# A change to a kernel

A Trainium2 kernel in raw Bass. Each change is traced through the code before it is run; then its result is given, and at the end why.

## The inputs

The reference program's inputs, by name, type and shape:

~~~text
r_x: int32 [2048, 24]
L0_rec_emb: float32 [24001, 32]
L0_rec_se_w1: float32 [3, 24]
L0_rec_se_w2: float32 [24, 3]
L0_rec_bl_W: float32 [276, 32, 32]
L0_rec_bl_b: float32 [276, 32]
L0_rec_w1: float32 [17664, 64]
L0_rec_b1: float32 [64]
L0_rec_g1: float32 [64]
L0_rec_be1: float32 [64]
L0_rec_w2: float32 [64, 32]
L0_rec_b2: float32 [32]
L0_rec_g2: float32 [32]
L0_rec_be2: float32 [32]
L0_rec_w3: float32 [32, 1]
L0_rec_b3: float32 [1]
~~~

## The kernel

This version passes the check below.

~~~python
from contextlib import ExitStack
import concourse.bass as bass
from concourse import mybir
F32 = mybir.dt.float32
F32R = mybir.dt.float32r
I32 = mybir.dt.int32
ALU = mybir.AluOpType
ACT = mybir.ActivationFunctionType
PARTS = 128
FIELDS_PER_BLOCK = 4
CB = 512
BN_EPS = 1e-5
EV_BLOCKS = 10
NAT_BLOCKS = 4
STACK_SLOTS = 7
Q_SLOTS = 5
Y_SLOTS = 3
W_PIECES = 4
MLP_PIECES = 4
ROWS_AT = (14, 40, 58)
HIDDEN_AT = 62
HIDDEN_APART = 2
GATES_AT = (67, 68, 69)
FIRST_SPLIT_AT = 71
SPLIT_AT = {6: 1, 18: 2, 30: 3, 42: 4, 57: 5}
HIGH_LEAD = 5
def plan_groups(F):
    nb = F // FIELDS_PER_BLOCK
    first = [i * F - i * (i + 1) // 2 for i in range(F)]
    def pair(i, j):
        return first[i] + j - i - 1
    groups, placed, tiles = [], [], 0
    def full_groups(i):
        nonlocal tiles
        for J in range(i // 4 + 1, nb):
            for q in range(4):
                placed.append((pair(i, 4 * J + q), tiles, q, len(groups)))
            groups.append((J, [(i, tiles)], True))
            tiles += 1
    for I in range(nb):
        i0, i1, i2, i3 = range(4 * I, 4 * I + 4)
        full_groups(i0)
        full_groups(i1)
        if I == nb - 2:
            full_groups(i2)
            full_groups(i3)
        x_group = (I, [(i0, tiles), (i1, tiles + 1)], False)
        y_group = (I, [(i1, tiles + 2), (i2, tiles + 3)], False)
        first_tile, tiles = tiles, tiles + 4
        if I < nb - 2:
            x_at = len(groups)
            groups.append(x_group)
            full_groups(i2)
            y_at = len(groups)
            groups.append(y_group)
            full_groups(i3)
        elif I == nb - 2:
            x_at, y_at = len(groups), len(groups) + 1
            groups += [x_group, y_group]
        else:
            y_at, x_at = len(groups), len(groups) + 1
            groups += [y_group, x_group]
        for q, j in ((1, i1), (2, i2), (3, i3)):
            placed.append((pair(i0, j), first_tile, q, x_at))
        placed.append((pair(i1, i3), first_tile + 1, 0, x_at))
        placed.append((pair(i1, i2), first_tile + 2, 2, y_at))
        placed.append((pair(i2, i3), first_tile + 3, 3, y_at))
    return groups, placed, tiles
def lay_out(F, E, bl_W, bl_b, w1, se_w1, se_w2, b1, g1, be1, w2, b2, g2, be2, w3, b3):
    import numpy as np
    groups, placed, tiles = plan_groups(F)
    M1, M2 = w1.shape[1], w3.shape[0]
    R = se_w1.shape[0]
    pair_weights = np.zeros((E, 4 * tiles, E), bl_W.dtype)
    mlp_weights = np.zeros((4, E, len(groups), 2, M1), w1.dtype)
    biases = np.zeros((4, E, len(groups)), bl_b.dtype)
    w1_of_pair = w1.reshape(2, -1, E, M1)
    for p, tile, q, g in placed:
        pair_weights[:, 4 * tile + q, :] = bl_W[p]
        mlp_weights[q, :, g, :, :] = w1_of_pair[:, p].transpose(1, 0, 2)
        biases[q, :, g] = bl_b[p]
    pair_weights = pair_weights.reshape(E, W_PIECES, -1).transpose(1, 0, 2)
    down = np.repeat(se_w1.T.reshape(-1, 4, R).transpose(1, 0, 2), E, axis=0)
    up = np.zeros((4, E, F * E), se_w2.dtype)
    up[:, 0:R, :] = np.repeat(se_w2.T, E, axis=1)
    vectors1 = np.tile(np.stack([b1, g1, be1], axis=1), (2, 1))
    second = np.zeros((2, M1, 2, M2), w2.dtype)
    third = np.zeros((4, M2, 4), w3.dtype)
    for half in range(2):
        second[half, :, half, :] = w2
    for n in range(4):
        third[n, :, n] = w3[:, 0]
    vectors2 = np.tile(np.stack([b2, g2, be2, np.full_like(b2, b3[0])], axis=1), (2, 1))
    return {"pair_weights": pair_weights.reshape(PARTS, -1), "mlp_weights": mlp_weights.reshape(PARTS, -1),
            "biases": biases.reshape(PARTS, -1), "down": down.reshape(PARTS, -1), "up": up.reshape(PARTS, -1),
            "vectors1": vectors1, "vectors2": vectors2,
            "second": second.reshape(PARTS, -1), "third": third.reshape(PARTS, -1)}
def build(nc, x, emb, pair_weights, mlp_weights, biases, down, up, vectors1, vectors2, second, third, out):
    B, F = x.shape
    rows, E = emb.shape
    vocab = (rows - 1) // F
    M1, M2 = second.shape[0] // 2, second.shape[1] // 2
    NB = F // FIELDS_PER_BLOCK
    R = down.shape[1] // NB
    NCH = B // CB
    TB = CB // PARTS
    assert E * FIELDS_PER_BLOCK == PARTS and M1 == 64 and M2 == 32 and B == 4 * CB
    groups, _, NT = plan_groups(F)
    NG = len(groups)
    NPAIR = NB // 2
    users = sorted({i for _, parts, _ in groups for i, _ in parts})
    NU = len(users)
    first_of_field = {i: min(g for g, (_, parts, _) in enumerate(groups) if i in [a for a, _ in parts]) for i in users}
    last_of_field = {i: max(g for g, (_, parts, _) in enumerate(groups) if i in [a for a, _ in parts]) for i in users}
    last_full_of_block = {J: max([g for g, (b, _, f) in enumerate(groups) if b == J and f], default=None)
                          for J in range(NB)}
    last_of_block = {J: max(g for g, (b, _, _) in enumerate(groups) if b == J) for J in range(NB)}
    plain_steps = [("group", g) for g in range(NG)]
    full_steps = []
    for g in range(NG):
        full_steps += [("rows", k) for k in range(NPAIR) if ROWS_AT[k] == g]
        full_steps += [("gates", k) for k in range(NPAIR) if GATES_AT[k] == g]
        full_steps.append(("group", g))
    assert len(full_steps) % Y_SLOTS == 0 and NG % Y_SLOTS == 0
    steps = [(n, kind, k) for n in range(NCH) for kind, k in (full_steps if n < NCH - 1 else plain_steps)]
    def field_at(i, n):
        at = n * NU + users.index(i)
        return at, at % STACK_SLOTS
    def stack_landed(i, n):
        at, _ = field_at(i, n)
        return (at // STACK_SLOTS + 1) * 64
    def field_before(i, n):
        at, _ = field_at(i, n)
        return None if at < STACK_SLOTS else (users[(at - STACK_SLOTS) % NU], (at - STACK_SLOTS) // NU)
    def ev_slot(J, n):
        return (n * NB + J) % EV_BLOCKS
    def block_before(J, n):
        m = n * NB + J - EV_BLOCKS
        return None if m < 0 else (m % NB, m // NB)
    with ExitStack() as ctx:
        def sb(name, shape, dt=F32):
            return ctx.enter_context(nc.sbuf_tensor(name, shape, dt))
        def ps(name, shape, dt=F32):
            return ctx.enter_context(nc.psum_tensor(name, shape, dt))
        def sem(name):
            return ctx.enter_context(nc.semaphore(name))
        pairW = sb("pairW", [PARTS, NT * PARTS], F32R)
        mlpW = sb("mlpW", [PARTS, NG, 2, M1])
        pair_bias = sb("pair_bias", [PARTS, NG])
        gate_down = sb("gate_down", [PARTS, NB, R])
        gate_up = sb("gate_up", [PARTS, F * E], F32R)
        ident = sb("ident", [PARTS, PARTS])
        w2s = sb("w2s", [PARTS, 2 * M2])
        w3s = sb("w3s", [PARTS, 4])
        vec1 = sb("vec1", [PARTS, 3])
        vec2 = sb("vec2", [2 * M2, 4])
        b3s = vec2[0:4, 3:4]
        EV = sb("EV", [PARTS, EV_BLOCKS, 2, CB])
        Q = sb("Q", [PARTS, Q_SLOTS, 2, CB])
        HL = sb("HL", [PARTS, 2, 2, 2, CB], F32R)
        stack = sb("stack", [PARTS, STACK_SLOTS, 2, CB], F32R)
        nat = sb("nat", [PARTS, NAT_BLOCKS, TB, PARTS])
        a_stack = sb("a_stack", [PARTS, CB], F32R)
        H = sb("H", [PARTS, 2, CB])
        xs = sb("xs", [PARTS, B // PARTS, F], I32)
        field_base = sb("field_base", [PARTS, F], I32)
        stats1 = sb("stats1", [PARTS, 4 * 6])
        stats2 = sb("stats2", [2 * M2, NCH * 6])
        bn = sb("bn", [PARTS, 2, 8])
        WP = NT * PARTS // W_PIECES
        w_low = EV[:, 6:9, :, :].rearrange("p j s b -> p (j s b)")[:, 0:WP]
        w_high = Q[:].rearrange("p k s b -> p (k s b)")[:, 0:WP].bitcast(F32R)
        up_raw = EV[:, 9, :, :].rearrange("p s b -> p (s b)")[:, 0:F * E]
        act1 = HL[:, 0, 0, :, :].bitcast(F32)
        act2 = HL[:, 0, 1, 0, :].bitcast(F32)
        lin2 = HL[0:2 * M2, 1, 0, :, :].bitcast(F32)
        probs = HL[0:4, 1, 1, 0, :].bitcast(F32)
        Y = [ps(f"Y{k}", [PARTS, 2, CB]) for k in range(Y_SLOTS)]
        sums = [ps(f"sums{k}", [PARTS, CB]) for k in range(2)]
        def acc(n):
            return sums[n % 2]
        def hidden_even(n):
            return sums[n % 2][0:R, :]
        def hidden_odd(n):
            return sums[n % 2][PARTS // 2:PARTS // 2 + R, :]
        def z_of(n):
            return EV[0:R, ev_slot(0, n), 1, :]
        def half_sums(n):
            return EV[0:M1, ev_slot(NB - 1, n), 1, :]
        def h_of(n):
            return H[(n % 2) * M1:(n % 2 + 1) * M1, n // 2, :]
        x_in, base_done, idx_done = sem("x_in"), sem("base_done"), sem("idx_done")
        ident_clear, ident_done, a_clear = sem("ident_clear"), sem("ident_done"), sem("a_clear")
        up_in, hi_up, up_ready = sem("up_in"), sem("hi_up"), sem("up_ready")
        w_in, hi_w, lo_w, pairW_in = sem("w_in"), sem("hi_w"), sem("lo_w"), [sem(f"pairW_in{c}") for c in range(W_PIECES)]
        down_in, bias_in, vectors_in = sem("down_in"), sem("bias_in"), sem("vectors_in")
        mlpW_in = [sem(f"mlpW_in{c}") for c in range(MLP_PIECES)]
        gathered = [sem(f"gathered{k}") for k in range(NAT_BLOCKS)]
        t_done, en_ready, vn_ready = sem("t_done"), sem("en_ready"), sem("vn_ready")
        z_done, z_even, z_summed = sem("z_done"), sem("z_even"), sem("z_summed")
        a_high, a_ready, a_split, b_done = sem("a_high"), sem("a_ready"), sem("a_split"), sem("b_done")
        hi_ready, lo_ready = sem("hi_ready"), sem("lo_ready")
        stack_in = [sem(f"stack_in{s}") for s in range(STACK_SLOTS)]
        swapped = [sem(f"swapped{J}") for J in range(NB)]
        y_done, q_done, q_free = sem("y_done"), sem("q_done"), sem("q_free")
        halves_moved, h_ready, stats_taken = sem("halves_moved"), sem("h_ready"), sem("stats_taken")
        stat1, sd1, norm1, act1_done = sem("stat1"), sem("sd1"), sem("norm1"), sem("act1_done")
        lin2_done, lin2_ready = sem("lin2_done"), sem("lin2_ready")
        stat2, sd2, norm2, act2_done = sem("stat2"), sem("sd2"), sem("norm2"), sem("act2_done")
        out_lin, prob_done, stored = sem("out_lin"), sem("prob_done"), sem("stored")
        GATHERS = 16 * FIELDS_PER_BLOCK * TB
        def gathered_through(J, n):
            return ((n * NB + J) // NAT_BLOCKS + 1) * GATHERS
        def nat_slot(J, n):
            return (n * NB + J) % NAT_BLOCKS
        mlp_groups = [range(c * NG // MLP_PIECES, (c + 1) * NG // MLP_PIECES) for c in range(MLP_PIECES)]
        block = ctx.enter_context(nc.Block())
        @block.sync
        def _(sp):
            sp.dma_start(xs[:], x.rearrange("(t p) f -> p t f", p=PARTS)).then_inc(x_in, 16)
            sp.dma_start(w_low, pair_weights).then_inc(w_in, 16)
            sp.dma_start(up_raw, up).then_inc(up_in, 16)
            sp.dma_start(gate_down[:].rearrange("p j r -> p (j r)"), down).then_inc(down_in, 16)
            sp.dma_start(pair_bias[:], biases).then_inc(bias_in, 16)
            def spread_weights(c):
                cols = slice(c * WP, (c + 1) * WP)
                sp.wait_ge(hi_w, 1)
                for q in (0, 1):
                    sp.dma_start(pairW[q * E:(q + 1) * E, cols].bitcast(F32),
                                 w_high[c * E:(c + 1) * E, :].bitcast(F32)).then_inc(pairW_in[c], 16)
                sp.wait_ge(lo_w, 1)
                for q in (2, 3):
                    sp.dma_start(pairW[q * E:(q + 1) * E, cols].bitcast(F32),
                                 w_low[c * E:(c + 1) * E, :]).then_inc(pairW_in[c], 16)
            def load_mlp(c):
                part = slice(mlp_groups[c].start, mlp_groups[c].stop)
                sp.dma_start(mlpW[:, part, :, :].rearrange("p g a m -> p (g a m)"),
                             mlp_weights[:, part.start * 2 * M1:part.stop * 2 * M1]).then_inc(mlpW_in[c], 16)
            for c in range(W_PIECES):
                spread_weights(c)
                load_mlp(c)
            sp.dma_start(vec1[:], vectors1).then_inc(vectors_in, 16)
            sp.dma_start(vec2[:], vectors2).then_inc(vectors_in, 16)
            sp.dma_start(w2s[:], second).then_inc(vectors_in, 16)
            sp.dma_start(w3s[:], third).then_inc(vectors_in, 16)
            def build_stack(i, n):
                I, r = i // 4, i % 4
                at, slot = field_at(i, n)
                sp.wait_ge(lo_ready, n * NB + I + 1)
                if at >= STACK_SLOTS:
                    before, its_chunk = field_before(i, n)
                    sp.wait_ge(y_done, its_chunk * NG + last_of_field[before] + 1)
                for q in range(4):
                    sp.dma_start(stack[q * E:(q + 1) * E, slot, :, :].bitcast(F32),
                                 HL[r * E:(r + 1) * E, I % 2, :, q % 2, :].bitcast(F32)).then_inc(stack_in[slot], 16)
            def swap(J, n):
                sp.wait_ge(lo_ready, n * NB + J + 1)
                if last_full_of_block[J] is not None:
                    sp.wait_ge(q_done, n * NG + last_full_of_block[J] + 1)
                where = ev_slot(J, n)
                sp.dma_start(EV[0:E, where, :, :], EV[3 * E:4 * E, where, :, :]).then_inc(swapped[J], 16)
            low_at = {J: g for g, J in SPLIT_AT.items()}
            for n in range(NCH):
                for i in users[0:4]:
                    build_stack(i, n)
                swap(0, n)
                for g in range(NG):
                    for i in users[4:]:
                        freed = last_of_field[users[users.index(i) - STACK_SLOTS]] + 1 if users.index(i) >= STACK_SLOTS else 0
                        if g == max(low_at[i // 4], freed):
                            build_stack(i, n)
                    for J in range(1, NB):
                        if g == max(low_at[J], last_full_of_block[J] + 1):
                            swap(J, n)
            sp.wait_ge(prob_done, 1)
            sp.dma_start(out.rearrange("(n b) -> n b", b=CB), probs).then_inc(stored, 16)
            sp.wait_ge(stored, 16)
        @block.gpsimd
        def _(pool):
            nc.gpsimd.iota(field_base[:], pattern=[[vocab, F]], base=0, channel_multiplier=0
                           ).then_inc(base_done, 1)
            pool.wait_ge(ident_clear, 1)
            nc.gpsimd.affine_select(out=ident[:], in_=ident[:], compare_op=ALU.not_equal, fill=1.0, base=0,
                                    pattern=[[-1, PARTS]], channel_multiplier=1).then_inc(ident_done, 1)
            pool.wait_ge(base_done, 1)
            pool.wait_ge(x_in, 16)
            nc.gpsimd.tensor_tensor(xs[:], xs[:], field_base[:].unsqueeze(1).to_broadcast([PARTS, B // PARTS, F]),
                                    ALU.add).then_inc(idx_done, 1)
            pool.wait_ge(idx_done, 1)
            for n in range(NCH):
                for J in range(NB):
                    m = n * NB + J - NAT_BLOCKS
                    if m >= 0:
                        pool.wait_ge(t_done, m // 2 + 1)
                    for t in range(TB):
                        for r in range(FIELDS_PER_BLOCK):
                            f = FIELDS_PER_BLOCK * J + r
                            nc.gpsimd.indirect_dma_start(
                                nat[:, nat_slot(J, n), t, r * E:(r + 1) * E], None, emb,
                                bass.IndirectOffsetOnAxis(ap=xs[:, n * TB + t, f:f + 1], axis=0)
                            ).then_inc(gathered[nat_slot(J, n)], 16)
        @block.tensor
        def _(pe):
            def fill_rows(k, slot, n):
                for J in (2 * k, 2 * k + 1):
                    pe.wait_ge(gathered[nat_slot(J, n)], gathered_through(J, n))
                    for t in range(TB):
                        mm = nc.tensor.transpose(Y[slot][:, J % 2, t * PARTS:(t + 1) * PARTS],
                                                 nat[:, nat_slot(J, n), t, :], ident[:])
                mm.then_inc(t_done, 1)
            def gate_hidden(k, n):
                pe.wait_ge(en_ready, n * NPAIR + k + 1)
                if k == 0 and n >= 2:
                    pe.wait_ge(h_ready, n - 1)
                for J, to in ((2 * k, hidden_even(n)), (2 * k + 1, hidden_odd(n))):
                    mm = nc.tensor.matmul(to, gate_down[:, J, :], EV[:, ev_slot(J, n), 0, :],
                                          start=(k == 0), stop=(k == NPAIR - 1))
                if k == NPAIR - 1:
                    mm.then_inc(z_done, 1)
            def fill_gates(k, slot, n):
                if k == 0:
                    pe.wait_ge(a_split, 2 * n + 2)
                for J in (2 * k, 2 * k + 1):
                    mm = nc.tensor.matmul(Y[slot][:, J % 2, :], gate_up[:, J * PARTS:(J + 1) * PARTS], a_stack[:],
                                          start=True, stop=True)
                mm.then_inc(b_done, 1)
            def fill_products(g, slot, n):
                _, parts, _ = groups[g]
                for i, tile in parts:
                    if g == first_of_field[i]:
                        pe.wait_ge(stack_in[field_at(i, n)[1]], stack_landed(i, n))
                    if n == 0:
                        pe.wait_ge(pairW_in[tile * PARTS // WP], 64)
                for s in range(2):
                    for k, (i, tile) in enumerate(parts):
                        mm = nc.tensor.matmul(Y[slot][:, s, :], pairW[:, tile * PARTS:(tile + 1) * PARTS],
                                              stack[:, field_at(i, n)[1], s, :],
                                              start=(k == 0), stop=(k == len(parts) - 1))
                mm.then_inc(y_done, 1)
            def contract(g, n):
                if n == 0 and g in [part.start for part in mlp_groups]:
                    pe.wait_ge(mlpW_in[[part.start for part in mlp_groups].index(g)], 16)
                if g == 0:
                    pe.wait_ge(z_summed, n + 1)
                pe.wait_ge(q_done, n * NG + g + 1)
                where = (n * NG + g) % Q_SLOTS
                for s in range(2):
                    mm = nc.tensor.matmul(acc(n)[s * M1:(s + 1) * M1, :], mlpW[:, g, s, :], Q[:, where, s, :],
                                          start=(g == 0), stop=(g == NG - 1))
                mm.then_inc(q_free, 1)
            def fill(step, slot):
                n, kind, k = step
                if kind == "group":
                    fill_products(k, slot, n)
                elif kind == "rows":
                    fill_rows(k, slot, n + 1)
                else:
                    fill_gates(k, slot, n + 1)
            def wait_taken(step):
                n, kind, k = step
                if kind == "group":
                    pe.wait_ge(q_done, n * NG + k + 1)
                elif kind == "rows":
                    pe.wait_ge(en_ready, (n + 1) * NPAIR + k + 1)
                else:
                    pe.wait_ge(vn_ready, (n + 1) * NPAIR + k + 1)
            pe.wait_ge(ident_done, 1)
            pe.wait_ge(down_in, 16)
            for k in range(NPAIR):
                fill_rows(k, k, 0)
                if k:
                    gate_hidden(k - 1, 0)
            gate_hidden(NPAIR - 1, 0)
            pe.wait_ge(up_ready, 2)
            for k in range(NPAIR):
                fill_gates(k, k, 0)
            for k in range(Y_SLOTS):
                pe.wait_ge(vn_ready, k + 1)
                fill(steps[k], k)
            for c in range(0, len(steps), Y_SLOTS):
                for slot in range(Y_SLOTS):
                    if c + Y_SLOTS + slot < len(steps):
                        wait_taken(steps[c + slot])
                        fill(steps[c + Y_SLOTS + slot], slot)
                for n, kind, k in steps[c:c + Y_SLOTS]:
                    if kind == "group":
                        contract(k, n)
                    elif kind == "rows":
                        gate_hidden(k, n + 1)
            pe.wait_ge(vectors_in, 16 * 4)
            for k in range(2):
                pe.wait_ge(act1_done, k + 1)
                nc.tensor.matmul(Y[k][0:2 * M2, 0, :], w2s[:], act1[:, k, :],
                                 start=True, stop=True).then_inc(lin2_done, 1)
            pe.wait_ge(act2_done, 2)
            nc.tensor.matmul(Y[2][0:4, 0, :], w3s[:], act2, start=True, stop=True).then_inc(out_lin, 1)
        @block.scalar
        def _(act):
            act.wait_ge(w_in, 16)
            nc.scalar.copy(w_high, w_low).then_inc(hi_w, 1)
            act.wait_ge(up_in, 16)
            nc.scalar.copy(gate_up[:], up_raw).then_inc(hi_up, 1)
            def take_rows(k, slot, n):
                act.wait_ge(t_done, n * NPAIR + k + 1)
                for J in (2 * k, 2 * k + 1):
                    if n == 1 and J < 4:
                        for c in range(W_PIECES):
                            act.wait_ge(pairW_in[c], 64)
                        act.wait_ge(up_ready, 2)
                    if block_before(J, n) is not None:
                        old, its_chunk = block_before(J, n)
                        act.wait_ge(q_done, its_chunk * NG + last_of_block[old] + 1)
                        if old == NB - 1:
                            act.wait_ge(h_ready, its_chunk + 1)
                first = ev_slot(2 * k, n)
                nc.scalar.copy(EV[:, first:first + 2, 0, :], Y[slot][:]).then_inc(en_ready, 1)
            def hidden(n):
                act.wait_ge(z_done, n + 1)
                if n == 0:
                    act.wait_ge(a_clear, 1)
                else:
                    act.wait_ge(b_done, n * NPAIR)
                nc.scalar.copy(z_of(n), hidden_even(n)).then_inc(z_even, 1)
                act.wait_ge(z_summed, n + 1)
                for q in range(2):
                    part = nc.scalar.activation(a_stack[q * E:q * E + R, :], z_of(n), ACT.Relu, scale=1.0 / E)
                part.then_inc(a_high, 1)
                act.wait_ge(a_high, n + 1)
                nc.scalar.activation(z_of(n), z_of(n), ACT.Relu, scale=1.0 / E).then_inc(a_ready, 1)
            def high(J, n):
                if J == 0:
                    act.wait_ge(vn_ready, n * NPAIR + 1)
                else:
                    act.wait_ge(vn_ready, n * NPAIR + J // 2 + 1)
                m = n * NB + J - 2
                if m >= 0:
                    for i in users:
                        if i // 4 == m % NB:
                            act.wait_ge(stack_in[field_at(i, m // NB)[1]], stack_landed(i, m // NB))
                nc.scalar.copy(HL[:, J % 2, :, 0, :], EV[:, ev_slot(J, n), :, :]).then_inc(hi_ready, 1)
            def move_halves(n):
                act.wait_ge(q_free, (n + 1) * NG)
                nc.scalar.activation(half_sums(n), acc(n)[M1:2 * M1, :], ACT.Identity, bias=vec1[M1:2 * M1, 0:1]
                                     ).then_inc(halves_moved, 1)
            for k in range(NPAIR):
                take_rows(k, k, 0)
            hidden(0)
            high(0, 0)
            act.wait_ge(vectors_in, 16 * 4)
            for c, (n, kind, k) in enumerate(steps):
                if kind == "rows":
                    take_rows(k, c % Y_SLOTS, n + 1)
                elif kind == "group":
                    for g, J in SPLIT_AT.items():
                        if k == max(0, g - HIGH_LEAD):
                            high(J, n)
                    if n < NCH - 1 and k == HIDDEN_AT:
                        hidden(n + 1)
                    if n < NCH - 1 and k == FIRST_SPLIT_AT:
                        high(0, n + 1)
                    if n and k == 0:
                        move_halves(n - 1)
            move_halves(NCH - 1)
            def take_root(layer, stat, sd, width):
                act.wait_ge(stat, 2)
                nc.scalar.activation(bn[0:width, layer, 3:4], bn[0:width, layer, 2:3], ACT.Sqrt).then_inc(sd, 1)
            take_root(0, stat1, sd1, PARTS)
            act.wait_ge(norm1, 4)
            for k in range(2):
                nc.scalar.activation(act1[:, k, :], H[:, k, :], ACT.Relu,
                                     scale=bn[:, 0, 5:6], bias=bn[:, 0, 7:8]).then_inc(act1_done, 1)
            for k in range(2):
                act.wait_ge(lin2_done, k + 1)
                nc.scalar.activation(lin2[:, k, :], Y[k][0:2 * M2, 0, :], ACT.Identity, bias=vec2[:, 0:1]
                                     ).then_inc(lin2_ready, 1)
            take_root(1, stat2, sd2, 2 * M2)
            act.wait_ge(norm2, 4)
            for k in range(2):
                nc.scalar.activation(act2[k * 2 * M2:(k + 1) * 2 * M2, :], lin2[:, k, :], ACT.Relu,
                                     scale=bn[0:2 * M2, 1, 5:6], bias=bn[0:2 * M2, 1, 7:8]).then_inc(act2_done, 1)
            act.wait_ge(out_lin, 1)
            nc.scalar.activation(probs, Y[2][0:4, 0, :], ACT.Sigmoid, bias=b3s).then_inc(prob_done, 1)
        @block.vector
        def _(dve):
            nc.vector.memset(ident[:], 0.0).then_inc(ident_clear, 1)
            nc.vector.memset(a_stack[:].bitcast(F32), 0.0).then_inc(a_clear, 1)
            dve.wait_ge(hi_w, 1)
            nc.vector.tensor_tensor(w_low.bitcast(F32R), w_low, w_high.bitcast(F32), ALU.subtract).then_inc(lo_w, 1)
            dve.wait_ge(hi_up, 1)
            for q in (1, 3):
                part = gate_up[q * E:(q + 1) * E, :]
                nc.vector.tensor_tensor(part, up_raw[q * E:(q + 1) * E, :], part.bitcast(F32), ALU.subtract
                                        ).then_inc(up_ready, 1)
            def sum_hidden(n):
                dve.wait_ge(z_even, n + 1)
                nc.vector.tensor_tensor(z_of(n), hidden_odd(n), z_of(n), ALU.add).then_inc(z_summed, 1)
            def split_hidden(n):
                dve.wait_ge(a_ready, n + 1)
                for q in (2, 3):
                    nc.vector.tensor_tensor(a_stack[q * E:q * E + R, :], z_of(n),
                                            a_stack[0:R, :].bitcast(F32), ALU.subtract).then_inc(a_split, 1)
            def gate_blocks(k, slot, n):
                dve.wait_ge(b_done, n * NPAIR + k + 1)
                first = ev_slot(2 * k, n)
                nc.vector.scalar_tensor_tensor(out=EV[:, first:first + 2, 1, :], in0=Y[slot][:], scalar=0.0,
                                               in1=EV[:, first:first + 2, 0, :], op0=ALU.max, op1=ALU.mult
                                               ).then_inc(vn_ready, 1)
            def low(J, n):
                dve.wait_ge(hi_ready, n * NB + J + 1)
                nc.vector.tensor_tensor(HL[:, J % 2, :, 1, :], EV[:, ev_slot(J, n), :, :],
                                        HL[:, J % 2, :, 0, :].bitcast(F32), ALU.subtract).then_inc(lo_ready, 1)
            def multiply(g, slot, n):
                J, parts, full = groups[g]
                is_y = not full and parts[0][0] % FIELDS_PER_BLOCK == 1
                if full:
                    dve.wait_ge(vn_ready, n * NPAIR + J // 2 + 1)
                elif not is_y:
                    dve.wait_ge(swapped[J], (n + 1) * 16)
                dve.wait_ge(y_done, n * NG + g + 1)
                at = n * NG + g
                if at >= Q_SLOTS:
                    dve.wait_ge(q_free, at - Q_SLOTS + 1)
                else:
                    for c in range(W_PIECES):
                        dve.wait_ge(pairW_in[c], 64)
                part = slice(2 * E if is_y else 0, PARTS)
                nc.vector.scalar_tensor_tensor(out=Q[part, at % Q_SLOTS, :, :], in0=Y[slot][part],
                                               scalar=pair_bias[part, g:g + 1],
                                               in1=EV[part, ev_slot(J, n), :, :], op0=ALU.add, op1=ALU.mult
                                               ).then_inc(q_done, 1)
            def add_halves(n):
                dve.wait_ge(halves_moved, n + 1)
                nc.vector.tensor_tensor(h_of(n), acc(n)[0:M1, :], half_sums(n), ALU.add).then_inc(h_ready, 1)
            def chunk_stats(n):
                dve.wait_ge(h_ready, n + 1)
                half = slice((n % 2) * M1, (n % 2 + 1) * M1)
                nc.vector.bn_stats(stats1[half, (n // 2) * 6:(n // 2 + 1) * 6], h_of(n)).then_inc(stats_taken, 1)
            sum_hidden(0)
            split_hidden(0)
            for k in range(NPAIR):
                gate_blocks(k, k, 0)
            low(0, 0)
            dve.wait_ge(bias_in, 16)
            for c, (n, kind, k) in enumerate(steps):
                if kind == "gates":
                    gate_blocks(k, c % Y_SLOTS, n + 1)
                elif kind == "group":
                    if k in SPLIT_AT:
                        low(SPLIT_AT[k], n)
                    if n < NCH - 1 and k == HIDDEN_AT:
                        sum_hidden(n + 1)
                    if n < NCH - 1 and k == HIDDEN_AT + HIDDEN_APART:
                        split_hidden(n + 1)
                    if n and k == Y_SLOTS:
                        add_halves(n - 1)
                        chunk_stats(n - 1)
                    multiply(k, c % Y_SLOTS, n)
                    if n < NCH - 1 and k == FIRST_SPLIT_AT:
                        low(0, n + 1)
            add_halves(NCH - 1)
            chunk_stats(NCH - 1)
            dve.wait_ge(vectors_in, 16 * 4)
            for layer, (stat, sd, norm, stats, vec, width) in enumerate((
                    (stat1, sd1, norm1, stats1, vec1, PARTS), (stat2, sd2, norm2, stats2, vec2, 2 * M2))):
                half = width // 2
                if layer == 1:
                    for k in range(2):
                        dve.wait_ge(lin2_ready, k + 1)
                        nc.vector.bn_stats(stats[:, k * 6:(k + 1) * 6], lin2[:, k, :]).then_inc(stats_taken, 1)
                before = (0, NCH + 2)[layer]
                dve.wait_ge(stats_taken, (NCH, NCH + 4)[layer])
                for k in range(2):
                    nc.vector.tensor_copy(stats[k * half:(k + 1) * half, 12:24],
                                          stats[(1 - k) * half:(2 - k) * half, 0:12]).then_inc(stats_taken, 1)
                dve.wait_ge(stats_taken, (NCH + 2, NCH + 6)[layer])
                col = [bn[0:width, layer, k:k + 1] for k in range(8)]
                nc.vector.bn_aggr(bn[0:width, layer, 0:2], stats[:]).then_inc(stat, 1)
                dve.wait_ge(stat, 1)
                nc.vector.tensor_scalar(col[2], col[1], BN_EPS, None, ALU.add).then_inc(stat, 1)
                dve.wait_ge(sd, 1)
                nc.vector.reciprocal(col[4], col[3]).then_inc(norm, 1)
                dve.wait_ge(norm, 1)
                nc.vector.tensor_tensor(col[5], col[4], vec[0:width, 1:2], ALU.mult).then_inc(norm, 1)
                dve.wait_ge(norm, 2)
                nc.vector.tensor_tensor(col[6], col[5], col[0], ALU.mult).then_inc(norm, 1)
                dve.wait_ge(norm, 3)
                nc.vector.tensor_tensor(col[7], vec[0:width, 2:3], col[6], ALU.subtract).then_inc(norm, 1)
_PLACED = ["pair_weights", "mlp_weights", "biases", "down", "up", "vectors1", "vectors2", "second", "third"]
def kernel(**inputs):
    import numpy as np
    import concourse.bacc as bacc
    from concourse.bass_utils import run_bass_kernel_spmd
    nc = bacc.Bacc("TRN2", target_bir_lowering=False, num_devices=1)
    given = {name.removeprefix("L0_rec_"): np.asarray(a) for name, a in inputs.items()}
    F, E = given["r_x"].shape[1], given["emb"].shape[1]
    placed = lay_out(F, E, *[given[n] for n in ("bl_W", "bl_b", "w1", "se_w1", "se_w2", "b1", "g1", "be1",
                                                "w2", "b2", "g2", "be2", "w3", "b3")])
    arrays, args = {}, []
    for name, a in [("x", given["r_x"]), ("emb", given["emb"])] + [(n, placed[n]) for n in _PLACED]:
        a = np.ascontiguousarray(a)
        arrays[f"in_{name}"] = a
        args.append(nc.dram_tensor(f"in_{name}", a.shape, mybir.dt.from_np(a.dtype), kind="ExternalInput").ap())
    out = nc.dram_tensor("out_prob", (arrays["in_x"].shape[0],), F32, kind="ExternalOutput").ap()
    build(nc, *args, out)
    r = run_bass_kernel_spmd(nc, [arrays], core_ids=[0])
    return r.results[0]["out_prob"]
~~~

## The check

Each version is built for the chip and then run in the instruction-level simulator with its race detector on. The run must end, and the outputs must be finite and agree with the reference within bounds. A version can fail by a data race, a semaphore race, a deadlock, NaN or inf, wrong values, a read of memory that it has not written, or a refusal by the build. The simulator fills memory that was never written with NaN and refuses most reads of bytes that still belong to an earlier tile.

## Change 1, to the kernel above

~~~diff
--- before.py
+++ after.py
@@ -4,6 +4,8 @@
 F32 = mybir.dt.float32
 F32R = mybir.dt.float32r
 I32 = mybir.dt.int32
+F16 = mybir.dt.float16
+BF16 = mybir.dt.bfloat16
 ALU = mybir.AluOpType
 ACT = mybir.ActivationFunctionType
 PARTS = 128
@@ -17,11 +19,16 @@
 Y_SLOTS = 3
 W_PIECES = 4
 MLP_PIECES = 4
-ROWS_AT = (14, 40, 58)
-HIDDEN_AT = 62
+PICK = 8
+TABLE_SLOTS = 3
+PART_SLOTS = 2
+HOT_SLOTS = 4
+SPREAD_SLOTS = 2
+ROWS_AT = ((8, 24, 54), (8, 30, 56), (14, 40, 58))
+HIDDEN_AT = (58, 60, 62)
 HIDDEN_APART = 2
-GATES_AT = (67, 68, 69)
-FIRST_SPLIT_AT = 71
+GATES_AT = ((63, 64, 65), (65, 66, 67), (67, 68, 69))
+FIRST_SPLIT_AT = (68, 69, 71)
 SPLIT_AT = {6: 1, 18: 2, 30: 3, 42: 4, 57: 5}
 HIGH_LEAD = 5
 def plan_groups(F):
@@ -116,13 +123,16 @@
                           for J in range(NB)}
     last_of_block = {J: max(g for g, (b, _, _) in enumerate(groups) if b == J) for J in range(NB)}
     plain_steps = [("group", g) for g in range(NG)]
-    full_steps = []
-    for g in range(NG):
-        full_steps += [("rows", k) for k in range(NPAIR) if ROWS_AT[k] == g]
-        full_steps += [("gates", k) for k in range(NPAIR) if GATES_AT[k] == g]
-        full_steps.append(("group", g))
-    assert len(full_steps) % Y_SLOTS == 0 and NG % Y_SLOTS == 0
-    steps = [(n, kind, k) for n in range(NCH) for kind, k in (full_steps if n < NCH - 1 else plain_steps)]
+    def full_steps(n):
+        found = []
+        for g in range(NG):
+            found += [("rows", k) for k in range(NPAIR) if ROWS_AT[n][k] == g]
+            found += [("gates", k) for k in range(NPAIR) if GATES_AT[n][k] == g]
+            found.append(("group", g))
+        assert len(found) % Y_SLOTS == 0
+        return found
+    assert NG % Y_SLOTS == 0
+    steps = [(n, kind, k) for n in range(NCH) for kind, k in (full_steps(n) if n < NCH - 1 else plain_steps)]
     def field_at(i, n):
         at = n * NU + users.index(i)
         return at, at % STACK_SLOTS
@@ -164,6 +174,7 @@
         H = sb("H", [PARTS, 2, CB])
         xs = sb("xs", [PARTS, B // PARTS, F], I32)
         field_base = sb("field_base", [PARTS, F], I32)
+        row_numbers = sb("row_numbers", [PARTS, PICK], I32)
         stats1 = sb("stats1", [PARTS, 4 * 6])
         stats2 = sb("stats2", [2 * M2, NCH * 6])
         bn = sb("bn", [PARTS, 2, 8])
@@ -171,6 +182,25 @@
         w_low = EV[:, 6:9, :, :].rearrange("p j s b -> p (j s b)")[:, 0:WP]
         w_high = Q[:].rearrange("p k s b -> p (k s b)")[:, 0:WP].bitcast(F32R)
         up_raw = EV[:, 9, :, :].rearrange("p s b -> p (s b)")[:, 0:F * E]
+        VP = vocab // PICK
+        TABLE = FIELDS_PER_BLOCK * PICK * E
+        HOT = FIELDS_PER_BLOCK * CB
+        spare_mlp = mlpW[:].rearrange("p g a m -> p (g a m)")[0:VP, NG // MLP_PIECES * 2 * M1:]
+        spare_hl = HL[:].rearrange("p j s k b -> p (j s k b)")
+        spare_q = Q[:].rearrange("p k s b -> p (k s b)")[0:VP, WP:]
+        tables = [spare_mlp[:, k * TABLE:(k + 1) * TABLE] for k in range(TABLE_SLOTS)]
+        rests = [spare_mlp[:, (TABLE_SLOTS + k) * TABLE:(TABLE_SLOTS + k + 1) * TABLE] for k in range(PART_SLOTS)]
+        lows_at = (TABLE_SLOTS + PART_SLOTS) * TABLE
+        lows = [spare_mlp[:, lows_at + k * TABLE // 2:lows_at + (k + 1) * TABLE // 2].bitcast(BF16)
+                for k in range(PART_SLOTS)]
+        hots = [spare_hl[0:VP, k * HOT // 2:(k + 1) * HOT // 2].bitcast(BF16) for k in range(HOT_SLOTS)]
+        spread_x = [spare_q[:, k * HOT // 2:(k + 1) * HOT // 2].bitcast(F16) for k in range(SPREAD_SLOTS)]
+        x_float = H[:, 0, 0:TB * F]
+        x_turned = H[0:F, 1, 0:CB // 2].bitcast(F16)
+        field_pick = H[0:F, 0, TB * F:TB * F + F // 2].bitcast(F16)
+        row_names = H[0:VP, 0, TB * F + F:TB * F + F + PICK]
+        def upper(words):
+            return words.bitcast(BF16).rearrange("p (n two) -> p n two", two=2)[:, :, 1]
         act1 = HL[:, 0, 0, :, :].bitcast(F32)
         act2 = HL[:, 0, 1, 0, :].bitcast(F32)
         lin2 = HL[0:2 * M2, 1, 0, :, :].bitcast(F32)
@@ -190,6 +220,12 @@
         def h_of(n):
             return H[(n % 2) * M1:(n % 2 + 1) * M1, n // 2, :]
         x_in, base_done, idx_done = sem("x_in"), sem("base_done"), sem("idx_done")
+        names_done, names_ready, x_floated, pick_ready = sem("names_done"), sem("names_ready"), sem("x_floated"), sem("pick_ready")
+        x_rows_done, x_turned_ready = sem("x_rows_done"), sem("x_turned_ready")
+        table_in = [sem(f"table_in{k}") for k in range(TABLE_SLOTS)]
+        rest_done, parts_ready = sem("rest_done"), sem("parts_ready")
+        spread_done, spread_ready = sem("spread_done"), sem("spread_ready")
+        hot_ready, hot_used = sem("hot_ready"), sem("hot_used")
         ident_clear, ident_done, a_clear = sem("ident_clear"), sem("ident_done"), sem("a_clear")
         up_in, hi_up, up_ready = sem("up_in"), sem("hi_up"), sem("up_ready")
         w_in, hi_w, lo_w, pairW_in = sem("w_in"), sem("hi_w"), sem("lo_w"), [sem(f"pairW_in{c}") for c in range(W_PIECES)]
@@ -210,16 +246,26 @@
         out_lin, prob_done, stored = sem("out_lin"), sem("prob_done"), sem("stored")
         GATHERS = 16 * FIELDS_PER_BLOCK * TB
         def gathered_through(J, n):
-            return ((n * NB + J) // NAT_BLOCKS + 1) * GATHERS
+            return (((n - 1) * NB + J) // NAT_BLOCKS + 1) * GATHERS
         def nat_slot(J, n):
-            return (n * NB + J) % NAT_BLOCKS
+            return ((n - 1) * NB + J) % NAT_BLOCKS
         mlp_groups = [range(c * NG // MLP_PIECES, (c + 1) * NG // MLP_PIECES) for c in range(MLP_PIECES)]
         block = ctx.enter_context(nc.Block())
         @block.sync
         def _(sp):
             sp.dma_start(xs[:], x.rearrange("(t p) f -> p t f", p=PARTS)).then_inc(x_in, 16)
+            def load_table(J):
+                if J >= TABLE_SLOTS:
+                    sp.wait_ge(hot_used, PICK * (J - TABLE_SLOTS + 1))
+                first = J * FIELDS_PER_BLOCK * vocab
+                sp.dma_start(tables[J % TABLE_SLOTS].rearrange("p (f k) -> p f k", f=FIELDS_PER_BLOCK),
+                             emb[first:first + FIELDS_PER_BLOCK * vocab, :].rearrange(
+                                 "(f p k) e -> p f (k e)", f=FIELDS_PER_BLOCK, p=VP)).then_inc(table_in[J % TABLE_SLOTS], 16)
+            load_table(0)
+            load_table(1)
             sp.dma_start(w_low, pair_weights).then_inc(w_in, 16)
             sp.dma_start(up_raw, up).then_inc(up_in, 16)
+            load_table(2)
             sp.dma_start(gate_down[:].rearrange("p j r -> p (j r)"), down).then_inc(down_in, 16)
             sp.dma_start(pair_bias[:], biases).then_inc(bias_in, 16)
             def spread_weights(c):
@@ -236,8 +282,13 @@
                 part = slice(mlp_groups[c].start, mlp_groups[c].stop)
                 sp.dma_start(mlpW[:, part, :, :].rearrange("p g a m -> p (g a m)"),
                              mlp_weights[:, part.start * 2 * M1:part.stop * 2 * M1]).then_inc(mlpW_in[c], 16)
+            load_mlp(0)
             for c in range(W_PIECES):
+                if c + TABLE_SLOTS < NB:
+                    load_table(c + TABLE_SLOTS)
                 spread_weights(c)
+            sp.wait_ge(hot_used, PICK * NB)
+            for c in range(1, MLP_PIECES):
                 load_mlp(c)
             sp.dma_start(vec1[:], vectors1).then_inc(vectors_in, 16)
             sp.dma_start(vec2[:], vectors2).then_inc(vectors_in, 16)
@@ -277,19 +328,22 @@
             sp.wait_ge(stored, 16)
         @block.gpsimd
         def _(pool):
-            nc.gpsimd.iota(field_base[:], pattern=[[vocab, F]], base=0, channel_multiplier=0
-                           ).then_inc(base_done, 1)
             pool.wait_ge(ident_clear, 1)
             nc.gpsimd.affine_select(out=ident[:], in_=ident[:], compare_op=ALU.not_equal, fill=1.0, base=0,
                                     pattern=[[-1, PARTS]], channel_multiplier=1).then_inc(ident_done, 1)
+            nc.gpsimd.iota(row_numbers[:], pattern=[[1, PICK]], base=0, channel_multiplier=PICK
+                           ).then_inc(names_done, 1)
+            nc.gpsimd.iota(field_base[:], pattern=[[vocab, F]], base=0, channel_multiplier=0
+                           ).then_inc(base_done, 1)
             pool.wait_ge(base_done, 1)
             pool.wait_ge(x_in, 16)
-            nc.gpsimd.tensor_tensor(xs[:], xs[:], field_base[:].unsqueeze(1).to_broadcast([PARTS, B // PARTS, F]),
+            later = xs[:, TB:, :]
+            nc.gpsimd.tensor_tensor(later, later, field_base[:].unsqueeze(1).to_broadcast([PARTS, B // PARTS - TB, F]),
                                     ALU.add).then_inc(idx_done, 1)
             pool.wait_ge(idx_done, 1)
-            for n in range(NCH):
+            for n in range(1, NCH):
                 for J in range(NB):
-                    m = n * NB + J - NAT_BLOCKS
+                    m = (n - 1) * NB + J - NAT_BLOCKS
                     if m >= 0:
                         pool.wait_ge(t_done, m // 2 + 1)
                     for t in range(TB):
@@ -365,10 +419,45 @@
                 else:
                     pe.wait_ge(vn_ready, (n + 1) * NPAIR + k + 1)
             pe.wait_ge(ident_done, 1)
-            pe.wait_ge(down_in, 16)
+            pe.wait_ge(x_floated, 1)
+            for t in range(TB):
+                mm = nc.tensor.transpose(Y[1][0:F, 0, t * PARTS:(t + 1) * PARTS], x_float[:, t * F:(t + 1) * F], ident[:])
+            mm.then_inc(x_rows_done, 1)
+            def spread_rows(u):
+                if u:
+                    pe.wait_ge(spread_ready, u)
+                for k in range(2):
+                    f = 2 * u + k
+                    mm = nc.tensor.matmul(Y[2][0:VP, k, :], field_pick[:, f:f + 1].to_broadcast([F, VP]), x_turned,
+                                          start=True, stop=True)
+                mm.then_inc(spread_done, 1)
+            def pick_rows(J):
+                slot = (J // 2) % 2
+                pe.wait_ge(parts_ready, J + 1)
+                if J == 4:
+                    pe.wait_ge(en_ready, 1)
+                parts = (upper(tables[J % TABLE_SLOTS]), upper(rests[J % PART_SLOTS]), lows[J % PART_SLOTS])
+                for k in range(PICK):
+                    if k % 4 == 0 and J + 1 < NB:
+                        spread_rows(2 * (J + 1) + k // 4)
+                    pe.wait_ge(hot_ready, J * PICK + k + 1)
+                    for a, part in enumerate(parts):
+                        for r in range(FIELDS_PER_BLOCK):
+                            at = (r * PICK + k) * E
+                            mm = nc.tensor.matmul(Y[slot][r * E:(r + 1) * E, J % 2, :], part[:, at:at + E],
+                                                  hots[(J * PICK + k) % HOT_SLOTS][:, r * CB:(r + 1) * CB],
+                                                  start=(k == 0 and a == 0), stop=(k == PICK - 1 and a == len(parts) - 1))
+                    mm.then_inc(hot_used, 1)
+            pe.wait_ge(pick_ready, 1)
+            pe.wait_ge(x_turned_ready, 1)
+            spread_rows(0)
+            spread_rows(1)
             for k in range(NPAIR):
-                fill_rows(k, k, 0)
-                if k:
+                pick_rows(2 * k)
+                pick_rows(2 * k + 1)
+                if k == 0:
+                    pe.wait_ge(down_in, 16)
+                else:
                     gate_hidden(k - 1, 0)
             gate_hidden(NPAIR - 1, 0)
             pe.wait_ge(up_ready, 2)
@@ -396,12 +485,20 @@
             nc.tensor.matmul(Y[2][0:4, 0, :], w3s[:], act2, start=True, stop=True).then_inc(out_lin, 1)
         @block.scalar
         def _(act):
-            act.wait_ge(w_in, 16)
-            nc.scalar.copy(w_high, w_low).then_inc(hi_w, 1)
-            act.wait_ge(up_in, 16)
-            nc.scalar.copy(gate_up[:], up_raw).then_inc(hi_up, 1)
+            act.wait_ge(x_rows_done, 1)
+            nc.scalar.copy(x_turned, Y[1][0:F, 0, :]).then_inc(x_turned_ready, 1)
+            def take_spread(u):
+                J, k = u // 2, u % 2
+                act.wait_ge(spread_done, u + 1)
+                if J >= SPREAD_SLOTS:
+                    act.wait_ge(hot_ready, PICK * (J - SPREAD_SLOTS + 1))
+                nc.scalar.copy(spread_x[J % SPREAD_SLOTS][:, k * 2 * CB:(k + 1) * 2 * CB],
+                               Y[2][0:VP].rearrange("p s b -> p (s b)")).then_inc(spread_ready, 1)
             def take_rows(k, slot, n):
-                act.wait_ge(t_done, n * NPAIR + k + 1)
+                if n == 0:
+                    act.wait_ge(hot_used, 2 * PICK * (k + 1))
+                else:
+                    act.wait_ge(t_done, (n - 1) * NPAIR + k + 1)
                 for J in (2 * k, 2 * k + 1):
                     if n == 1 and J < 4:
                         for c in range(W_PIECES):
@@ -442,8 +539,19 @@
                 act.wait_ge(q_free, (n + 1) * NG)
                 nc.scalar.activation(half_sums(n), acc(n)[M1:2 * M1, :], ACT.Identity, bias=vec1[M1:2 * M1, 0:1]
                                      ).then_inc(halves_moved, 1)
-            for k in range(NPAIR):
-                take_rows(k, k, 0)
+            for J in range(NB):
+                if J == 2:
+                    act.wait_ge(w_in, 16)
+                    nc.scalar.copy(w_high, w_low).then_inc(hi_w, 1)
+                    act.wait_ge(up_in, 16)
+                    nc.scalar.copy(gate_up[:], up_raw).then_inc(hi_up, 1)
+                take_spread(2 * J)
+                take_spread(2 * J + 1)
+                if J == 3:
+                    take_rows(0, 0, 0)
+                if J == 5:
+                    take_rows(1, 1, 0)
+            take_rows(2, 0, 0)
             hidden(0)
             high(0, 0)
             act.wait_ge(vectors_in, 16 * 4)
@@ -454,9 +562,9 @@
                     for g, J in SPLIT_AT.items():
                         if k == max(0, g - HIGH_LEAD):
                             high(J, n)
-                    if n < NCH - 1 and k == HIDDEN_AT:
+                    if n < NCH - 1 and k == HIDDEN_AT[n]:
                         hidden(n + 1)
-                    if n < NCH - 1 and k == FIRST_SPLIT_AT:
+                    if n < NCH - 1 and k == FIRST_SPLIT_AT[n]:
                         high(0, n + 1)
                     if n and k == 0:
                         move_halves(n - 1)
@@ -484,13 +592,40 @@
         def _(dve):
             nc.vector.memset(ident[:], 0.0).then_inc(ident_clear, 1)
             nc.vector.memset(a_stack[:].bitcast(F32), 0.0).then_inc(a_clear, 1)
-            dve.wait_ge(hi_w, 1)
-            nc.vector.tensor_tensor(w_low.bitcast(F32R), w_low, w_high.bitcast(F32), ALU.subtract).then_inc(lo_w, 1)
-            dve.wait_ge(hi_up, 1)
-            for q in (1, 3):
-                part = gate_up[q * E:(q + 1) * E, :]
-                nc.vector.tensor_tensor(part, up_raw[q * E:(q + 1) * E, :], part.bitcast(F32), ALU.subtract
-                                        ).then_inc(up_ready, 1)
+            dve.wait_ge(x_in, 16)
+            nc.vector.tensor_copy(x_float, xs[:, 0:TB, :].rearrange("p t f -> p (t f)")).then_inc(x_floated, 1)
+            dve.wait_ge(ident_done, 1)
+            nc.vector.tensor_copy(field_pick, ident[0:F, 0:F]).then_inc(pick_ready, 1)
+            dve.wait_ge(names_done, 1)
+            nc.vector.tensor_copy(row_names, row_numbers[0:VP, :]).then_inc(names_ready, 1)
+            dve.wait_ge(names_ready, 1)
+            def cut_table(J):
+                dve.wait_ge(table_in[J % TABLE_SLOTS], 16 * (J // TABLE_SLOTS + 1))
+                if J >= PART_SLOTS:
+                    dve.wait_ge(hot_used, PICK * (J - PART_SLOTS + 1))
+                table, rest = tables[J % TABLE_SLOTS], rests[J % PART_SLOTS]
+                nc.vector.tensor_tensor(rest, table, upper(table), ALU.subtract).then_inc(rest_done, 1)
+                dve.wait_ge(rest_done, J + 1)
+                nc.vector.tensor_tensor(lows[J % PART_SLOTS], rest, upper(rest), ALU.subtract).then_inc(parts_ready, 1)
+            cut_table(0)
+            for J in range(NB):
+                dve.wait_ge(spread_ready, 2 * (J + 1))
+                for k in range(PICK):
+                    at = J * PICK + k
+                    if k == 4 and J + 1 < NB:
+                        cut_table(J + 1)
+                    if at >= HOT_SLOTS:
+                        dve.wait_ge(hot_used, at - HOT_SLOTS + 1)
+                    nc.vector.tensor_scalar(hots[at % HOT_SLOTS], spread_x[J % SPREAD_SLOTS], row_names[:, k:k + 1], None,
+                                            ALU.is_equal).then_inc(hot_ready, 1)
+                if J == 1:
+                    dve.wait_ge(hi_w, 1)
+                    nc.vector.tensor_tensor(w_low.bitcast(F32R), w_low, w_high.bitcast(F32), ALU.subtract).then_inc(lo_w, 1)
+                    dve.wait_ge(hi_up, 1)
+                    for q in (1, 3):
+                        part = gate_up[q * E:(q + 1) * E, :]
+                        nc.vector.tensor_tensor(part, up_raw[q * E:(q + 1) * E, :], part.bitcast(F32), ALU.subtract
+                                                ).then_inc(up_ready, 1)
             def sum_hidden(n):
                 dve.wait_ge(z_even, n + 1)
                 nc.vector.tensor_tensor(z_of(n), hidden_odd(n), z_of(n), ALU.add).then_inc(z_summed, 1)
@@ -547,15 +682,15 @@
                 elif kind == "group":
                     if k in SPLIT_AT:
                         low(SPLIT_AT[k], n)
-                    if n < NCH - 1 and k == HIDDEN_AT:
+                    if n < NCH - 1 and k == HIDDEN_AT[n]:
                         sum_hidden(n + 1)
-                    if n < NCH - 1 and k == HIDDEN_AT + HIDDEN_APART:
+                    if n < NCH - 1 and k == HIDDEN_AT[n] + HIDDEN_APART:
                         split_hidden(n + 1)
                     if n and k == Y_SLOTS:
                         add_halves(n - 1)
                         chunk_stats(n - 1)
                     multiply(k, c % Y_SLOTS, n)
-                    if n < NCH - 1 and k == FIRST_SPLIT_AT:
+                    if n < NCH - 1 and k == FIRST_SPLIT_AT[n]:
                         low(0, n + 1)
             add_halves(NCH - 1)
             chunk_stats(NCH - 1)
~~~

### Trace

1. Hunks in order.
   - Constants: F16 and BF16 names; PICK=8 and slot counts; ROWS_AT, HIDDEN_AT, GATES_AT and FIRST_SPLIT_AT become per chunk.
   - `full_steps(n)` builds each chunk's list.
   - `row_numbers` is a new SBUF tensor. Views `tables`, `rests`, `lows` lie in mlpW, `hots` in HL, `spread_x` in Q, and `x_float`, `x_turned`, `field_pick`, `row_names` in H.
   - Fifteen semaphores are added. Gather counts are based on n-1.
   - SP: table loads, and `load_mlp` is moved. Pool: row iota, indices only from tile TB, gathers from chunk 1.
   - PE: x transposes into Y[1], spreads into Y[2], picks into Y[0]/Y[1]. ACT: spread copies, with weight rounding moved to J==2. DVE: table cuts and one-hot compares. Step loops use indexed constants.

2. Sizes. The constants imply F=24 and E=32: NB=6, and the groups number 22+18+14+10+6+2=72, with NT=84. WP=84*128/4=2688. Every full chunk has 78 steps, divisible by 3. B=2048 and TB=4. The code has `vocab = (rows - 1) // F`, which is 1000 for the printed inputs; rows spread over VP=vocab/8=125 partitions, and the change needs vocab divisible by 8 and at most 1024, which holds.

3. Do the views fit and stay disjoint?
   - mlpW has 9216 words. The spare part starts at 18*128=2304, leaving 6912. Tables take 3072, rests 2048 and lows 1024, so 6144 fits, and `load_mlp(0)` ends exactly at 2304.
   - Q has 5120 words; after 2688 remain 2432, and `spread_x` takes 2048.
   - HL has 4096 words per partition; four hots of 1024 fill it exactly.
   - In H, `x_float` is 0:96, `field_pick` 96:108, `row_names` 120:128, and `x_turned` is in the second plane.
   Row_numbers adds only 32 bytes. Semaphores come to about 86 of the 256 on the core, of which some are reserved.

4. Value mapping. The table DMA splits a field's rows as `(f p k)`, so row v sits at partition v//8, piece v%8. The iota has channel multiplier 8 and step 1, giving p*8+k. The slice `at = (r * PICK + k) * E` matches `(k e)` inside field r. x_turned column t*128+p matches the batch order of `(t p) f`. Integers below 1024 are exact in fp16, and the one-hot row of `field_pick` copies them through the matmul. The output partition r*32+e equals what `fill_rows` gave.

5. Precision. `upper` takes the second bf16 of each little-endian word, a truncation. Table minus upper leaves at most 16 significant bits; rest minus its upper leaves about 8, which bf16 holds. The three parts times exact 0/1 rebuild the fp32 row. All operands of one matmul are bf16 pairs or fp16 pairs.

6. Matmul legality and PSUM bits. Picks write `Y[slot][r * E:(r + 1) * E, J % 2, :]`, starting at 0/32/64/96, each its own quadrant. Start is true for k=0, a=0 in every r. The Trainium skill's PSUM page says the clear covers only the bank times the written quadrants, so r=1's start leaves r=0 intact. Each output is 512 columns. DVE writes none of the new narrow outputs to PSUM; ACT writes fp16 x_turned to SBUF.

7. First trips. PE waits `ident_done` and `x_floated`, transposes into Y[1]; ACT copies x_turned; PE waits `pick_ready` and `x_turned_ready`, then spread_rows(0). spread_rows(1) waits spread_ready 1, given by take_spread(0). DVE cuts table 0, waits spread_ready 2, writes hots 0..3, cuts table 1 at k=4 (load issued without a wait), then waits hot_used 1. PE pick_rows(0) at k=0 spreads u=2 after spread_ready 2, and has hot_ready 1. No cycle here.

8. Middle trips: can the weight work block? PE pick_rows(1) issues u=4 and at k=4 needs spread_ready 5. ACT at J==2 first waits w_in and up_in, both issued before any SP wait, then take_spread(4) needs hot_ready 8, already passed. DVE after J=1 waits hi_w, which ACT gives without DVE. SP: load_table(3) waits hot_used 8; spread_weights(0) waits lo_w; load_table(4) waits 16; load_table(5) waits 24. cut_table(4) falls in J=3, whose predecessors need none of the later loads. The chain closes.

9. Buffer reuse. Could rest/low slot 0 be rewritten while PE reads J=0? cut_table(2) waits hot_used 8. Hot slot reuse at `at` waits at-3, so the user at-4 is finished. spread_x slot 0 for J=2 waits hot_ready 8, all compares of J=0. The DVE read of tables[0] precedes parts_ready, hence hot_used 8, hence load_table(3). The in-engine RAW on rest is covered by `dve.wait_ge(rest_done, J + 1)`, on row_names by names_ready.

10. Y slots. Y[1] is picked at J=2 after x_turned_ready. J=4 writes Y[0] after en_ready 1. ACT reaches take_rows(0) at J==3 after u=6,7, both issued in pick_rows(2), and needs hot_used 16. take_rows(1) at J==5 follows u=10,11, issued in pick_rows(4), which is released by en_ready 1. take_rows(2,0,0) waits 48. fill_gates reaches Y[0] only after gate_hidden(2) waited en_ready 3. Y[2]'s last ACT read signals spread_ready 12, which DVE waits for before hot_ready 41 that PE waits for.

11. Handing back borrowed memory. `sp.wait_ge(hot_used, PICK * NB)` precedes mlpW pieces 1..3. ACT waited hot_used 48 before high(0,0) writes HL. First Q writes are DVE's own, after waits on work that follows PE's wait for its last compare (`hot_ready` 48), and pairW_in covers w_high. H is written by add_halves only from chunk 1 on.

12. Renumbered gathers. Chunk 1 blocks 0..3 fill nat slots 0..3 unwaited; block 4 waits t_done 1. fill_rows increments t_done from chunk 1 on, and take_rows waits (n-1)*3+k+1. gathered_through uses the same base as nat_slot. Pool changes xs from tile 4 on while DVE reads tiles 0..3, so those bytes are disjoint.

13. Earlier schedule. Chunk 0 rows at 8 and 24 write EV slots 6..9, guarded by pairW_in and up_ready. Rows k=2 at 54 reuse slots 0,1; block 1's last group is 39. In chunk 1, rows at 8 need sums[0]: h_ready 1 comes from DVE at group 3, earlier in its order. Rows at 30 reuse blocks 4,5 of chunk 0, with h_ready 1. In chunk 2, rows at 14 reuse blocks 2,3 of chunk 1.

14. Hidden and gates, chunk 0. Rows index 56 gives z_done at that cycle's end; hidden sits at index 61. DVE split_hidden is at index 63 before multiply(60), while PE fills gates index 66 only after wait_taken of 63. high(0,1) at group 68 needs stack copies of fields 16..19; field 19 reuses field 12's slot, freed after group 58. swap(5) needs group 67, before 68's low. No loop arises.

15. Weighing. No fault was found. The riskiest new access is the HL/mlpW borrowing, closed by the hot_used 48 waits. What remains open is the builder's acceptance of the zero-step stationary `to_broadcast([F, VP])`. The forecast is that the version passes.

Verdict before the run: it passes the check (chance of passing: 82 in 100).

### Result

The version passed the check. It also gave the right result on a Trainium2 chip.

## Why change 1 passed

A near version deadlocked:

~~~text
DeadlockException: Deadlock detected!
simulate(): machine quiescent with 40 timeline(s) still parked — deadlock:
  core 0 I-1903: parked on SemWait { wait: SyncWait { sync_type: semaphore, id: 116, ant_name: Some("hot_ready"), wait_mode: sem_ge_imm, wait_value: Some(21), wait_reg: None }, receive_overhead_ns: 29 }
  core 0 I-1921: parked on Devic
~~~

From that version to this one:

~~~diff
--- before.py
+++ after.py
@@ -285,7 +285,7 @@
             load_mlp(0)
             for c in range(W_PIECES):
-                spread_weights(c)
                 if c + TABLE_SLOTS < NB:
                     load_table(c + TABLE_SLOTS)
+                spread_weights(c)
             sp.wait_ge(hot_used, PICK * NB)
             for c in range(1, MLP_PIECES):
@@ -619,5 +619,5 @@
                     nc.vector.tensor_scalar(hots[at % HOT_SLOTS], spread_x[J % SPREAD_SLOTS], row_names[:, k:k + 1], None,
                                             ALU.is_equal).then_inc(hot_ready, 1)
-                if J == 2:
+                if J == 1:
                     dve.wait_ge(hi_w, 1)
                     nc.vector.tensor_tensor(w_low.bitcast(F32R), w_low, w_high.bitcast(F32), ALU.subtract).then_inc(lo_w, 1)
~~~

The easiest place to break is the loop between SP and DVE over the borrowed weights. `spread_weights(0)` contains `sp.wait_ge(lo_w, 1)`, and `cut_table(3)`, run by DVE in J=2 at k=4, needs the second load into `tables[0]`. Two orders in the passing code keep them apart: `load_table(c + TABLE_SLOTS)` stands before `spread_weights(c)`, and `if J == 1:` makes DVE give `lo_w` before it enters J=2.

The near version had neither. SP waited for `lo_w` before issuing table 3, while DVE waited in `cut_table(3)` for that table and would give `lo_w` only after J=2. The count in the message fits: compares 16 to 19 were issued, the cut stands before compare 2*8+4=20, and so a wait for `hot_ready` 21 (likely PE's, in `pick_rows(2)`) is never met.

By the code either order alone opens this cycle: with the load first, table 3 needs only `hot_used` 8; with J == 1, `lo_w` precedes the cut. Neither half was run alone. The rule comes from the code: each queue waits in program order, so an increment placed behind a wait that depends on it never comes.

The trace in hindsight. The forecast was right. Step 8 decided it: it puts `load_table(3)` before the `lo_w` wait, and DVE's weight work after J=1. One step is false. Step 13: "block 1's last group is 39"; it is 35, the y group, since groups 36 to 39 are the full groups of field 7 for blocks 2 to 5. Row step 54 clears either number. The result settles the doubt left open in step 15: the build took `to_broadcast([F, VP])`.

To carry over. When a load is placed on a queue next to a wait for another engine's result, find that engine's first use of the load in its own program order: the load must be issued before the wait, or the result given before the use.
